# A change to a kernel

A Trainium2 kernel in Tile for eight cores. Each change is traced through the code before it is run; then its result is given, and at the end why.

## The inputs

From the reference program:

~~~python
kernel_name = 'mk_seq_postln_d1_jaxref_r4_d4c86f'
_drawn_inputs = setup_float32
def setup_float32(seed: int=0):
    np.random.seed(seed)
    _w = jnp.asarray
    def _L0_attn_setup():
        import jax, jax.numpy as jnp
        import numpy as np
        B, T, D = (2, 512, 1024)
        H = 32
        HKV = 1
        HD = D // H
        key = jax.random.key(0)
        ks = jax.random.split(key, 9)
        s = lambda fan_in: 1.0 / np.sqrt(fan_in)
        return {'x': jax.random.normal(ks[0], (B, T, D), dtype=jnp.float32), 'wq_w': jax.random.normal(ks[1], (H * HD, D), dtype=jnp.float32) * s(D), 'wq_b': jax.random.normal(ks[2], (H * HD,), dtype=jnp.float32) * 0.02, 'wk_w': jax.random.normal(ks[3], (HKV * HD, D), dtype=jnp.float32) * s(D), 'wk_b': jax.random.normal(ks[4], (HKV * HD,), dtype=jnp.float32) * 0.02, 'wv_w': jax.random.normal(ks[5], (HKV * HD, D), dtype=jnp.float32) * s(D), 'wv_b': jax.random.normal(ks[6], (HKV * HD,), dtype=jnp.float32) * 0.02, 'wo_w': jax.random.normal(ks[7], (D, H * HD), dtype=jnp.float32) * s(H * HD), 'wo_b': jax.random.normal(ks[8], (D,), dtype=jnp.float32) * 0.02}
    _L0_attn_in = _L0_attn_setup()
    def _L0_ffn_setup():
        import jax, jax.numpy as jnp
        import numpy as np
        FP8_MAX = 448.0
        EPS = 1e-12
        key = jax.random.key(0)
        kx, kw = jax.random.split(key)
        x = jax.random.normal(kx, (8, 512, 1024), dtype=jnp.float32)
        weight = jax.random.normal(kw, (1024, 1024), dtype=jnp.float32) * 0.02
        return {'x': x, 'weight': weight}
    _L0_ffn_in = _L0_ffn_setup()
    _d = {'L0_attn_x': _L0_attn_in['x'], 'L0_attn_wq_w': _L0_attn_in['wq_w'], 'L0_attn_wq_b': _L0_attn_in['wq_b'], 'L0_attn_wk_w': _L0_attn_in['wk_w'], 'L0_attn_wk_b': _L0_attn_in['wk_b'], 'L0_attn_wv_w': _L0_attn_in['wv_w'], 'L0_attn_wv_b': _L0_attn_in['wv_b'], 'L0_attn_wo_w': _L0_attn_in['wo_w'], 'L0_attn_wo_b': _L0_attn_in['wo_b'], 'L0_ffn_weight': _L0_ffn_in['weight']}
    _x0 = _d['L0_attn_x']
    _d['L0_attn_x'] = jax.random.normal(jax.random.fold_in(jax.random.key(0), 1), (2, 2048, 1024), dtype=_x0.dtype)
    del _x0
    return _d
def setup_float32(seed=0):
    import zlib
    import numpy as np
    out = dict(_drawn_inputs(seed))
    spreads = {}
    factors = {'L0_attn_wq_b': 31.818, 'L0_attn_wk_b': 64.0, 'L0_attn_wo_b': 3.015}
    for name, (base, spread) in spreads.items():
        noise = np.random.default_rng([zlib.crc32(name.encode()), seed]).standard_normal(out[name].shape)
        drawn = base * np.exp(spread * noise) if base else spread * noise
        out[name] = jnp.asarray(drawn.astype(out[name].dtype))
    for name, factor in factors.items():
        out[name] = (out[name] * factor).astype(out[name].dtype)
    return out
def setup_inputs():
    return {k: jnp.asarray(v).astype(jnp.bfloat16) for k, v in setup_float32(0).items()}
~~~

## The kernel

This version passes the check below.

~~~python
from concourse import bass, mybir
from concourse.libnrt import PhysicalAddress, get_dma_mask_from_physical
from concourse.replica_groups import logical_to_physical_core_id
BF = mybir.dt.bfloat16
F32 = mybir.dt.float32
ACTF = mybir.ActivationFunctionType
ALU = mybir.AluOpType
ENG = mybir.EngineType
AX = mybir.AxisListType
D, H, HD, NT = 1024, 32, 32, 512
EPS = 1e-5
PE_NS = 1 / 1.95
TILES = [3, 1, 0, 2]
ALL8 = [list(range(8))]
def input_shard_spec():
    eight = ("core_a", "core_b", "hbm")
    return {"L0_attn_x": ("core_a", None, None),
            "L0_attn_wo_w": (None, eight)}
def kernel(tc, ins, outs):
    nc = tc.nc
    PSUM = bass.MemoryType.PSUM
    with tc.tile_pool(name="const", bufs=1) as cp, \
         tc.tile_pool(name="pt", bufs=5) as ptp, \
         tc.tile_pool(name="work", bufs=2) as wp, \
         tc.tile_pool(name="ps_s", bufs=2, space=PSUM) as ps_s, \
         tc.tile_pool(name="ps_a", bufs=1, space=PSUM) as ps_a, \
         tc.tile_pool(name="ps_m", bufs=1, space=PSUM) as ps_m, \
         tc.manual_schedule(engines={ENG.PE, ENG.Activation, ENG.DVE, ENG.Pool, ENG.SP}):
        body(tc, nc, ins, outs[0], cp, ptp, wp, ps_s, ps_a, ps_m)
def body(tc, nc, ins, out, cp, ptp, wp, ps_s, ps_a, ps_m):
    startup = tc.tile_pool(name="startup", bufs=1)
    sp = startup.__enter__()
    x = ins["L0_attn_x"]
    wq, bq = ins["L0_attn_wq_w"], ins["L0_attn_wq_b"]
    wk, bk = ins["L0_attn_wk_w"], ins["L0_attn_wk_b"]
    wv, bv = ins["L0_attn_wv_w"], ins["L0_attn_wv_b"]
    wo, bo = ins["L0_attn_wo_w"], ins["L0_attn_wo_b"]
    wf = ins["L0_ffn_weight"]
    def after(dma, dep, why):
        tc.add_manual_dep(dma.ins, dep.ins.name,
                          mybir.DependencyInfo(mybir.DependencyClass.Sync, mybir.DependencyReason.DATA), reason=why)
    pid_s = nc.sync.partition_id()
    c_s = nc.sync.snap(pid_s % 4)
    wkvn = sp.tile([64, D], BF, name="wkvn")
    nc.scalar.dma_start(out=wkvn[0:32, :], in_=wk[:, :])
    nc.scalar.dma_start(out=wkvn[32:64, :], in_=wv[:, :])
    xr = x[0].rearrange("(j c) d -> c j d", c=4)
    xnat = sp.tile([128, 4, D], BF, name="xnat")
    for a in range(4):
        nc.sync.dma_start(out=xnat[:, a, :],
                          in_=xr[bass.ds(c_s, 1), a * 128:(a + 1) * 128, :].rearrange("o j d -> (o j) d"))
    wqn = sp.tile([128, 3, D], BF, name="wqn")
    nc.sync.dma_start(out=wqn[:, 0:2, :], in_=wq[0:256, :].rearrange("(h p) d -> p h d", p=128))
    nc.sync.dma_start(out=wqn[:, 2, :], in_=wq[bass.ds(pid_s * 128, 128), :])
    bnat = sp.tile([32, 128], BF, name="bnat")
    ident = cp.tile([128, 128], BF, name="ident")
    ones = cp.tile([128, 512], BF, name="ones")
    nc.vector.memset(ones[:], 1.0)
    nc.vector.memset(ident[:], 1.0)
    nc.vector.memset(bnat[:], 0.0)
    row = lambda b: b[:].rearrange("(o p) -> o p", o=1)
    nc.scalar.dma_start(out=bnat[16:17, 0:32], in_=row(bk))
    nc.scalar.dma_start(out=bnat[16:17, 32:64], in_=row(bv))
    nc.scalar.dma_start(out=bnat[0:8, :], in_=bq[:].rearrange("(h p) -> h p", p=128))
    nc.scalar.dma_start(out=bnat[8:16, :], in_=bo[:].rearrange("(h p) -> h p", p=128))
    nc.scalar.preload_act_table_set("natural_log_exp_and_others")
    nc.gpsimd.affine_select(out=ident[:], in_=ident[:], pattern=[[-1, 128]], compare_op=ALU.is_equal,
                            fill=0.0, base=0, channel_multiplier=1)
    m4 = sp.tile([32, 4, 128], BF, name="m4")
    nc.vector.memset(m4[:], 1.0)
    nc.gpsimd.affine_select(out=m4[:].rearrange("j c (e i) -> j c e i", e=4),
                            in_=m4[:].rearrange("j c (e i) -> j c e i", e=4),
                            pattern=[[1, 4], [-1, 4], [-4, 32]], compare_op=ALU.is_ge,
                            fill=0.0, base=0, channel_multiplier=4)
    pd = [cp.tile([128, 4, 4, 4, 128], BF, name=f"pd{i}") for i in range(2)]
    def zero_pd(eng, i):
        for e in range(1, 4):
            eng.memset(pd[i][:, e, :, :, 0:32 * e], 0.0)
    zero_pd(nc.gpsimd, 0)
    pid_v = nc.vector.partition_id()
    c_v = nc.vector.snap(pid_v % 4)
    b_v = nc.vector.snap(pid_v // 4)
    msel = sp.tile([32, 128], BF, name="msel")
    nc.vector.tensor_copy(msel[:], m4[:, bass.ds(c_v, 1), :].rearrange("j o p -> j (o p)"))
    warm = ps_s.tile([128, 512], F32, name="warm", tag="s")
    def warmup(n):
        for i in range(n):
            nc.tensor.matmul(warm[:], ones[:, 0:128], ones[:], start=True, stop=True)
    warmup(8)
    wkvT = sp.tile([128, 8, 64], BF, name="wkvT")
    biasT = cp.tile([128, 32], F32, name="biasT")
    mask = cp.tile([128, 32], BF, name="mask")
    pt = ps_a.tile([128, 8, 64], BF, name="tpa", tag="a")
    for d in range(8):
        nc.tensor.transpose(pt[:, d, :], wkvn[:, d * 128:(d + 1) * 128], ident[0:64, 0:64])
    nc.vector.tensor_copy(wkvT[:], pt[:])
    warmup(4)
    xT = sp.tile([128, 8, NT], BF, name="xT")
    kvl = sp.tile([64, NT], BF, name="kvl")
    pkv = ps_m.tile([64, 512], F32, name="pkv", tag="m")
    tps = []
    def kv_mm(a):
        cs = slice(a * 128, (a + 1) * 128)
        for d in range(8):
            nc.tensor.matmul(pkv[:, cs], wkvT[:, d, :], xT[:, d, cs], start=(d == 0), stop=(d == 7))
    tp1 = ps_s.tile([128, 3, 8, 128], BF, name="tp", tag="s")
    tp2 = None
    for a in range(4):
        if a == 3:
            tp2 = ps_s.tile([128, 3, 8, 128], BF, name="tp2", tag="s")
        pt = tp1[:, a, :, :] if a < 3 else tp2[:, 0, :, :]
        for d in range(8):
            nc.tensor.transpose(pt[:, d, :], xnat[:, a, d * 128:(d + 1) * 128], ident[:])
        cs = slice(a * 128, (a + 1) * 128)
        nc.vector.tensor_copy(xT[:, 0:5, cs], pt[:, 0:5, :])
        nc.scalar.copy(xT[:, 5:8, cs], pt[:, 5:8, :])
        if a:
            kv_mm(a - 1)
        else:
            warmup(4)
        if a == 3:
            pt = ps_a.tile([128, 64], BF, name="tpb", tag="a")
            nc.tensor.transpose(pt[:, 0:32], bnat[:], ident[0:32, 0:32])
            nc.tensor.transpose(pt[:, 32:64], msel[:], ident[0:32, 0:32])
            nc.vector.tensor_copy(biasT[:], pt[:, 0:32])
            nc.vector.tensor_copy(mask[:], pt[:, 32:64])
    kv_mm(3)
    kv_evac = nc.vector.tensor_scalar(kvl[:], pkv[:], biasT[0:64, 16:17], None, op0=ALU.add)
    wqTl = sp.tile([128, 3, 8, 128], BF, name="wqTl")
    tq = [ps_a.tile([128, 8, 128], BF, name="tpq", tag="a")[:], tp2[:, 1, :, :], tp2[:, 2, :, :]]
    for k in (0, 2, 1):
        for d in range(8):
            nc.tensor.transpose(tq[k][:, d, :], wqn[:, k, d * 128:(d + 1) * 128], ident[:])
        (nc.scalar.copy if k == 1 else nc.vector.tensor_copy)(wqTl[:, k, :, :], tq[k])
    wqT = sp.tile([128, 8, 8, 128], BF, name="wqT")
    kva = sp.tile([64, 8, NT], BF, name="kva")
    with tc.collective(replica_groups=ALL8, shared_outs=[wqT[:], kva[:]], sems=2) as cc:
        s0, s1 = cc.sems
        i0 = cc.remote_dma_broadcast_einops(kva[:], kvl[:], remote_sem=s0, repeat="R p f -> S p R f")
        i1 = cc.remote_dma_broadcast_einops(wqT[:].rearrange("p r d h -> p r (d h)"),
                                            wqTl[:, 2, :, :].rearrange("p d h -> p (d h)"),
                                            remote_sem=s1, repeat="R p f -> S p R f")
        cc.wait_inc(s0, i0, acquire=[kva[:]])
        cc.wait_inc(s1, i1, acquire=[wqT[:]])
    qT = cp.tile([128, 8, NT], BF, name="qT")
    xbT = cp.tile([128, 8, NT], BF, name="xbT")
    kT = cp.tile([128, 16, 4, 32], BF, name="kT")
    vT = sp.tile([32, 16, 4, 32], BF, name="vT")
    vv = cp.tile([128, 16, 33], BF, name="vv")
    nc.vector.memset(vv[:, :, 32:33], 1.0)
    def pieces(mms, per, hold):
        out_, cur, cols, first = [], [], 0, True
        for i, (c, f) in enumerate(mms):
            cur.append(f)
            cols += c
            if cols >= per or i == len(mms) - 1:
                lastp = i == len(mms) - 1
                out_.append((cols * PE_NS, first, hold if lastp else 0, (lambda fs=cur: [f() for f in fs])))
                cur, cols, first = [], 0, False
        return out_
    def run(items):
        for it in items:
            it[3]()
    tail = [None]
    def mtile(shape, dtype, name):
        if tail[0] is None:
            return ps_m.tile(shape, dtype, name=name, tag="m")
        tail[0] += 1
        return (ps_m, ps_s, ps_s)[tail[0] % 3].tile(shape, dtype, name=name, tag="mss"[tail[0] % 3])
    def wq_l(h, d):
        return wqTl[:, h, d, :] if h < 2 else wqT[:, h, d, :]
    def qa_items(h0, nh, alt=False):
        st = {}
        cs = slice(TILES[0] * 128, TILES[0] * 128 + 128)
        def mm(k, d):
            if k == 0 and d == 0:
                st["pq"] = ps_a.tile([128, nh, 128], F32, name="pq", tag="a") if alt else mtile([128, nh, 128], F32, "pq")
            nc.tensor.matmul(st["pq"][:, k, :], wq_l(h0 + k, d), xT[:, d, cs], start=(d == 0), stop=(d == 7))
            if k == nh - 1 and d == 7:
                nc.vector.tensor_tensor(qT[:, h0:h0 + nh, cs], st["pq"][:],
                                        biasT[:, h0:h0 + nh].unsqueeze(2).to_broadcast([128, nh, 128]), op=ALU.add)
        return pieces([(128, lambda k=k, d=d: mm(k, d)) for k in range(nh) for d in range(8)], 512, 600)
    def qb_items(h):
        st = {}
        lo, hi = (0, 384) if TILES[0] == 3 else (128, 512)
        def mm(d):
            if d == 0:
                st["pq"] = mtile([128, 384], F32, "pq")
            nc.tensor.matmul(st["pq"][:], wq_l(h, d), xT[:, d, lo:hi], start=(d == 0), stop=(d == 7))
            if d == 7:
                nc.vector.tensor_scalar(qT[:, h, lo:hi], st["pq"][:], biasT[:, h:h + 1], None, op0=ALU.add)
        return pieces([(384, lambda d=d: mm(d)) for d in range(8)], 384, 600)
    woT = cp.tile([128, 8, D], BF, name="woT")
    def wo_items():
        st = {}
        def tr(d):
            if d == 0:
                st["p"] = mtile([128, 8, 128], BF, "tpo")
            nc.tensor.transpose(st["p"][:, d, :], won[:, d, :], ident[:])
            if d == 7:
                woS = sp.tile([128, D], BF, name="woS")
                woC = sp.tile([128, D], BF, name="woC")
                sm = sp.tile([128, 2], F32, name="wsum")
                nc.vector.tensor_copy(woS[:], st["p"][:].rearrange("p d h -> p (d h)"))
                nc.vector.reduce_sum(sm[:, 0:1], woS[:], axis=AX.X)
                nc.vector.tensor_scalar(sm[:, 1:2], sm[:, 0:1], 1.0 / D, None, op0=ALU.mult)
                nc.vector.tensor_scalar(woC[:], woS[:], sm[:, 1:2], None, op0=ALU.subtract)
                with tc.collective(replica_groups=ALL8, shared_outs=[woT[:]], sems=1) as cc:
                    (recv,) = cc.sems
                    inc = cc.remote_dma_broadcast_einops(woT[:], woC[:], remote_sem=recv, repeat="R p f -> S p R f")
                    cc.wait_inc(recv, inc, acquire=[woT[:]])
        return pieces([(128, lambda d=d: tr(d)) for d in range(8)], 512, 900)
    def xmean_pre(eng=None):
        for o in range(8):
            nc.gpsimd.tensor_scalar(xbT[:, o, :], xT[:, o, :], biasT[:, 8 + o:9 + o], None, op0=ALU.add)
        xs = sp.tile([128, NT], F32, name="xs")
        nc.gpsimd.tensor_tensor(xs[:], xbT[:, 0, :], xbT[:, 1, :], op=ALU.add)
        for o in range(2, 8):
            nc.gpsimd.tensor_tensor(xs[:], xs[:], xbT[:, o, :], op=ALU.add)
        xs16 = sp.tile([128, 2, NT], BF, name="xs16")
        nc.gpsimd.tensor_copy(xs16[:, 0, :], xs[:])
        nc.gpsimd.tensor_tensor(xs16[:, 1, :], xs[:], xs16[:, 0, :], op=ALU.subtract)
        return xs16
    def xmean_items():
        def f():
            p = mtile([128, 512], F32, "pk")
            for k in range(2):
                nc.tensor.matmul(p[:], ones[:, 0:128], xs16[:, k, :], start=(k == 0), stop=(k == 1))
            xm = sp.tile([128, NT], BF, name="xm")
            nc.vector.tensor_scalar(xm[:], p[:], 1.0 / D, None, op0=ALU.mult)
            for o in range(8):
                nc.gpsimd.tensor_tensor(xbT[:, o, :], xbT[:, o, :], xm[:], op=ALU.subtract)
        return [(525.0, True, 900, f)]
    delayed = []
    now = [0]
    def delay(n, f):
        delayed.append((now[0] + n, f))
    def post_items(t, A):
        last = t == TILES[-1]
        qs = slice(t * 128, (t + 1) * 128)
        st = {}
        hsplit = 6 if last else 8
        def tr(h):
            if h == 0:
                st["AT"] = wp.tile([128, 8, 128], BF, name="AT", tag="AT")
            if h in (0, hsplit):
                st["h0"] = h
                st["p"] = mtile([128, 8, 128], BF, "tpt")
            nc.tensor.transpose(st["p"][:, h - st["h0"], :], A[:, h * 128:(h + 1) * 128], ident[:])
            if h in (hsplit - 1, 7):
                nc.vector.tensor_copy(st["AT"][:, st["h0"]:h + 1, :], st["p"][:, 0:h + 1 - st["h0"], :])
        def wom(ob, k, h, h0, h1):
            o = ob * 4 + k
            if k == 0 and h == h0:
                st["p"] = mtile([128, 4, 128], F32, "pk")
                if ob == 0 and h1 == 8:
                    st["hT"] = wp.tile([128, 8, 128], BF, name="hT", tag="hT")
                    st["hs"] = wp.tile([128, 8, 128], BF, name="hs", tag="hs")
            nc.tensor.matmul(st["p"][:, k, :], woT[:, h, o * 128:(o + 1) * 128], st["AT"][:, h, :],
                             start=(h == h0), stop=(h == h1 - 1))
            if k == 3 and h == h1 - 1:
                os = slice(ob * 4, ob * 4 + 4)
                if h1 < 8:
                    if ob == 0:
                        st["hP"] = cp.tile([128, 8, 128], F32, name="hP")
                    nc.vector.tensor_tensor(st["hP"][:, os, :], st["p"][:], xbT[:, os, qs], op=ALU.add)
                    return
                hT, hs = st["hT"], st["hs"]
                nc.vector.tensor_tensor(hT[:, os, :], st["p"][:], st["hP"][:, os, :] if last else xbT[:, os, qs],
                                        op=ALU.add)
                if last:
                    nc.scalar.activation(hs[:, os, :], hT[:, os, :], ACTF.Square)
                else:
                    nc.gpsimd.tensor_tensor(hs[:, os, :], hT[:, os, :], hT[:, os, :], op=ALU.mult)
        def half(n, i):
            hT = st["hT"]
            if i == 0:
                st["p%d" % n] = mtile([128, 512], F32, "pk")
                if n == 0:
                    if not last:
                        st["u"] = wp.tile([128, D], F32, name="u", tag="u")
                    st["bs"] = wp.tile([128, 2, 6], F32, name="bs", tag="bs")
                    st["s"] = wp.tile([128, 8], F32, name="sm", tag="sm")
            p = st["p%d" % n]
            if i < 8:
                nc.tensor.matmul(p[:], hT[:, i, :], wfn[:, i, n * 512:(n + 1) * 512],
                                 start=(i == 0), stop=False, skip_group_check=True)
            else:
                d = i - 8
                nc.tensor.matmul(p[:, d * 128:(d + 1) * 128], hT[:, 4 * n + d, :], ident[:],
                                 start=False, stop=(d == 3), skip_group_check=True)
            if i == 11:
                if last:
                    nc.vector.bn_stats(st["bs"][:, n, :], p[:])
                else:
                    us = st["u"][:, n * 512:(n + 1) * 512]
                    nc.vector.tensor_copy(us, p[:])
                    nc.vector.bn_stats(st["bs"][:, n, :], us)
        def stats():
            ps = mtile([128, 1], F32, "pst")
            for d in range(8):
                nc.tensor.matmul(ps[:], st["hs"][:, d, :], ones[:, 0:1], start=(d == 0), stop=(d == 7))
            nc.vector.tensor_scalar(st["s"][:, 0:1], ps[:], 1.0 / D, EPS, op0=ALU.mult, op1=ALU.add)
        def fin():
            s = st["s"]
            mv = wp.tile([128, 2], F32, name="mv", tag="mv")
            nc.vector.bn_aggr(mv[:], st["bs"][:])
            nc.vector.scalar_tensor_tensor(s[:, 1:2], s[:, 0:1], EPS, mv[:, 1:2], op0=ALU.mult, op1=ALU.add)
            def act():
                nc.scalar.activation(s[:, 2:3], s[:, 1:2], ACTF.Ln)
                nc.scalar.activation(s[:, 3:4], s[:, 2:3], ACTF.Exp, scale=-0.5)
                y = wp.tile([128, D], BF, name="y", tag="y")
                if last:
                    nc.vector.scalar_tensor_tensor(s[:, 4:5], mv[:, 0:1], -1.0, s[:, 3:4], op0=ALU.mult, op1=ALU.mult)
                    nc.vector.tensor_scalar(y[:, 0:512], st["p0"][:], mv[:, 0:1], s[:, 3:4],
                                            op0=ALU.subtract, op1=ALU.mult)
                    nc.scalar.activation(y[:, 512:1024], st["p1"][:], ACTF.Identity, bias=s[:, 4:5], scale=s[:, 3:4])
                    send(y, t * 128, 2)
                else:
                    nc.vector.tensor_scalar(y[:], st["u"][:], mv[:, 0:1], s[:, 3:4], op0=ALU.subtract, op1=ALU.mult)
                    send(y, t * 128, 1)
            delay(0 if last else 2, act)
        trs = lambda h0, h1: pieces([(128, lambda h=h: tr(h)) for h in range(h0, h1)], 512, 600)
        wos = lambda ob, h0, h1: pieces([(128, lambda k=k, h=h: wom(ob, k, h, h0, h1)) for k in range(4)
                                         for h in range(h0, h1)], 512, 700)
        ffn = lambda n: pieces([(512 if i < 8 else 128, lambda i=i: half(n, i)) for i in range(12)], 512, 1300)
        if last:
            early = trs(0, 6) + wos(0, 0, 6) + wos(1, 0, 6)
            order = [(0, 0, 4), (1, 0, 4), (0, 4, 12), (1, 4, 12)]
            ff = [(0.0, False, 0, lambda n=n, a=a, b=b: [half(n, i) for i in range(a, b)]) for n, a, b in order]
            return early, trs(6, 8) + wos(0, 6, 8) + wos(1, 6, 8) + ff + [(0.0, False, 0, stats), (0.0, False, 0, fin)]
        return [], (trs(0, 8) + wos(0, 0, 8) + wos(1, 0, 8) + ffn(0) + [(8 * 25.0, True, 400, stats)] + ffn(1)
                    + [(0.0, False, 0, fin)])
    sender = {}
    def open_sends():
        late = sender["pool"] = tc.tile_pool(name="late", bufs=1)
        lp = late.__enter__()
        land = []
        for i, t in enumerate(TILES):
            if i < 2:
                land.append(nc.dram_tensor(f"land{i}", [8, 128, D], BF)[:].rearrange("r p d -> p r d"))
            else:
                land.append(lp.tile([128, 8, D], BF, name=f"ya{i}")[:])
        sender["land"] = land
        sender["cm"] = tc.collective(replica_groups=ALL8, shared_outs=land, sems=len(TILES) + 1)
        sender["cc"] = sender["cm"].__enter__()
        sender["n"] = 0
        sender["sem"] = 0
    def close_sends():
        sender["cm"].__exit__(None, None, None)
        sender["pool"].__exit__(None, None, None)
    def send(y, j0, parts):
        if not sender:
            startup.__exit__(None, None, None)
            open_sends()
        cc, i = sender["cc"], sender["n"]
        sender["n"] += 1
        w = D // parts
        land = [(sender["land"][i][:, :, k * w:(k + 1) * w], y[:, k * w:(k + 1) * w]) for k in range(parts)]
        sems = [cc.sems[sender["sem"] + k] for k in range(parts)]
        sender["sem"] += parts
        for arm in tc.SwitchCoreId([ENG.Pool]):
            rank = arm.logical % 8
            phys = [logical_to_physical_core_id(arm.logical - rank + r, arm.node_id_4, trn_type="TRN2")
                    for r in range(8)]
            masks = [get_dma_mask_from_physical(phys[r], phys[0]) for r in range(8)]
            if rank:
                to = PhysicalAddress.from_phys(phys[0], node_id=arm.node_id_4)
                for (ya, yy), recv in zip(land, sems):
                    cc.remote_dma(ya[:, rank, :], yy, remote_sem=recv, pid=to.pnc, routing_id=to.rid,
                                  dma_engine_mask=masks[rank])
            else:
                if i == 0:
                    cc.wait_entry_barrier(synchronizes=[land[0][0]])
                for (ya, _), recv in zip(land, sems):
                    cc.wait_inc(recv, sum(bin(m).count("1") for m in masks[1:]), acquire=[ya])
        with tc.If(pid_s == 0):
            o = [out[b].rearrange("(j c) d -> j c d", c=4)[j0:j0 + 128, :, :] for b in range(2)]
            for k, (ya, yy) in enumerate(land):
                nc.sync.dma_start(out=o[0][:, 0:1, k * w:(k + 1) * w], in_=yy.unsqueeze(1))
            for k, (ya, yy) in enumerate(land):
                nc.sync.dma_start(out=o[0][:, 1:4, k * w:(k + 1) * w], in_=ya[:, 1:4, :])
                nc.sync.dma_start(out=o[1][:, :, k * w:(k + 1) * w], in_=ya[:, 4:8, :])
    def spread(dst, p0, n0, n1):
        src = kva[p0:p0 + 32, bass.ds(b_v * 4, 4), n0 * 32:n1 * 32].rearrange("p e (n i) -> p n e i", i=32)
        return nc.vector.tensor_copy(dst[:, n0:n1, :, :], src)
    spreads = [spread(kT[32 * g:32 * g + 32], 0, 0, 2) for g in range(4)]
    first_spread = spreads[0]
    run(qa_items(0, 2))
    for g in range(4):
        spread(kT[32 * g:32 * g + 32], 0, 2, 16)
    spread(vT[:], 32, 0, 16)
    wfn = cp.tile([128, 8, D], BF, name="wfn")
    won = sp.tile([128, 8, 128], BF, name="won")
    dma = nc.sync.dma_start(out=won[:], in_=wo[:, :].rearrange("(k p) c -> p k c", p=128))
    after(dma, first_spread, "let the exchanges go first")
    for i in range(4):
        nc.sync.dma_start(out=wfn[:, 2 * i:2 * i + 2, :],
                          in_=wf[256 * i:256 * (i + 1), :].rearrange("(k p) n -> p k n", p=128))
    zero_pd(nc.gpsimd, 1)
    xs16 = xmean_pre()
    units = []
    avgroups = []
    def full_units(t, o):
        ids = []
        for m in range(2 * t):
            ids.append([])
            for g in range(4):
                ids[-1].append(len(units))
                units.append(dict(kind=("f",), t=t, g=g, w=512, hg=2 * o + 1,
                                  mm=[(2 * m + k, 2 * o, 2, t * 128, 128, k * 256) for k in range(2)]))
        return ids
    pdn = [0]
    def diag_units(t, pr):
        buf = pdn[0] % 2
        pdn[0] += 1
        ids = {}
        for e, parts in ((0, ((0, 0),)), (1, ((1, 0),)), (2, ((2, 0), (3, 256)))):
            for g in range(4):
                for ee, _ in parts:
                    ids.setdefault(ee, []).append(len(units))
                units.append(dict(kind=("d", e, buf, pr, t), t=t, g=g, w=[512, 384, 384][e], hg=4 * pr + 3,
                                  parts=parts,
                                  mm=[(4 * t + ee, 4 * pr, 4, t * 128 + 32 * ee, 128 - 32 * ee, off)
                                      for ee, off in parts]))
        return buf, ids
    for t in TILES:
        for pr in range(2):
            o = 2 * pr
            f0 = full_units(t, o)
            buf, dg = diag_units(t, pr)
            f1 = full_units(t, o + 1)
            for oo, fu in ((o, f0), (o + 1, f1)):
                seq = []
                df = [("d", e, buf, dg[e]) for e in range(4)]
                ff = [("f", m, fu[m]) for m in range(2 * t)]
                seq = ff + df if oo == o else df + ff
                for i, q in enumerate(seq):
                    avgroups.append(dict(t=t, o=oo, q=q, first=i == 0, last=i == len(seq) - 1,
                                         need=max(q[-1])))
    triples = [list(range(i, min(i + 3, len(units)))) for i in range(0, len(units), 3)]
    def emit_s(tr):
        s = ps_s.tile([128, 3, 512], F32, name="s", tag="s")
        for k in range(2):
            for si, ui in enumerate(tr):
                U = units[ui]
                if k < len(U["mm"]):
                    kb, h0, nh, q0, w, off = U["mm"][k]
                    g = U["g"]
                    nc.tensor.matmul(s[:, si, off:off + nh * w], kT[32 * g:32 * g + 32, kb, :, :].rearrange("p c i -> p (c i)"),
                                     qT[32 * g:32 * g + 32, h0:h0 + nh, q0:q0 + w], start=True, stop=True)
        return s
    SC = float(HD) ** -0.5
    masks = []
    def emit_exp(tr, s):
        p = None
        ns = 0.0
        i = 0
        while i < len(tr):
            U = units[tr[i]]
            j = i
            while j < len(tr) and units[tr[j]]["kind"] == U["kind"]:
                j += 1
            if U["kind"][0] == "f":
                if p is None:
                    p = ptp.tile([128, 3, 512], BF, name="p", tag="p")
                nc.scalar.activation(p[:, i:j, :], s[:, i:j, :], ACTF.Exp, scale=SC)
                for a in range(i, j):
                    units[tr[a]]["loc"] = (p, a)
                ns += (j - i) * 512 / 1.2 + 51
            else:
                buf = U["kind"][2]
                g0 = U["g"]
                for ee, off in U["parts"]:
                    w = 128 - 32 * ee
                    dst = pd[buf][:, ee, g0:g0 + j - i, :, :]
                    nc.scalar.activation(dst[:, :, :, 32 * ee:128],
                                         s[:, i:j, off:off + 4 * w].rearrange("p n (h q) -> p n h q", h=4),
                                         ACTF.Exp, scale=SC)
                    dm = dst[:, :, :, 32 * ee:32 * ee + 32].rearrange("p n h q -> p (n h) q")
                    masks.append((dm, 4 * (j - i)))
                    ns += (j - i) * 4 * w / 1.2 + 51
            i = j
        return ns
    avt = {}
    At = {}
    posts = {}
    def emit_av(G):
        t, o = G["t"], G["o"]
        if G["first"]:
            avt[0] = ps_a.tile([128, 8, 33], F32, name="av", tag="a")
            if o == 0:
                At[t] = wp.tile([128, D], BF, name="A", tag="A")
        a = avt[0]
        q = G["q"]
        lst = []
        if q[0] == "f":
            for k in range(2):
                for g in range(4):
                    p, sl = units[q[2][g]]["loc"]
                    for hl in range(2):
                        lst.append((hl * 4 + g, 2 * q[1] + k, p[:, sl, (k * 2 + hl) * 128:(k * 2 + hl) * 128 + 128]))
        else:
            e, buf = q[1], q[2]
            for g in range(4):
                for hl in range(2):
                    lst.append((hl * 4 + g, 4 * t + e, pd[buf][:, e, g, (o % 2) * 2 + hl, :]))
        for i, (h, kb, lhs) in enumerate(lst):
            nc.tensor.matmul(a[:, h, :], lhs, vv[:, kb, :], start=G["first"] and i == 0, stop=G["last"],
                             skip_group_check=True)
        if G["last"]:
            rc = wp.tile([128, 8], F32, name="rc", tag="rc")
            nc.vector.reciprocal(rc[:], a[:, :, 32])
            nc.vector.tensor_tensor(At[t][:, o * 256:(o + 1) * 256].rearrange("p (h e) -> p h e", e=32), a[:, :, 0:32],
                                    rc[:].unsqueeze(2).to_broadcast([128, 8, 32]), op=ALU.mult)
            if o == 2:
                posts[t] = post_items(t, At[t])
                fill.extend(posts[t][0])
            if o == 3:
                fill.extend(posts[t][1])
        return len(lst) * 25.0
    fill = []
    qdone = {TILES[0]: 1}
    def qmark(t, h):
        def f():
            qdone[t] = h
        return (0.0, False, 0, f)
    fill.extend(qa_items(2, 2) + [qmark(TILES[0], 3)] + qa_items(4, 4) + [qmark(TILES[0], 7)])
    fill.extend(wo_items())
    for h in range(8):
        fill.extend(qb_items(h) + [qmark(-1, h)])
        if h == 2:
            fill.extend(xmean_items())
    clk = dict(pe=0.0, dve=0.0, misc=0.0, av=0.0)
    def on_dve(ready, cost):
        clk["dve"] = max(clk["dve"], ready) + cost
        return clk["dve"]
    def do_fill(it):
        c, need, hold, f = it
        if need:
            clk["pe"] = max(clk["pe"], clk["misc"])
        f()
        clk["pe"] += c
        if hold:
            clk["misc"] = on_dve(clk["pe"] + 250, min(hold, 650)) + 100
            clk["dve"] += max(0, hold - 650)
    def need_q(tr):
        for u in tr:
            t, h = units[u]["t"], units[u]["hg"]
            while qdone.get(t if t == TILES[0] else -1, -1) < h:
                do_fill(fill.pop(0))
    N = len(triples)
    stiles = {0: emit_s(triples[0]), 1: emit_s(triples[1])}
    pv = ps_m.tile([128, 16, 32], BF, name="pv", tag="m")
    for n in range(16):
        nc.tensor.transpose(pv[:, n, :], vT[:, n, :, :].rearrange("p c i -> p (c i)"), ident[0:32, 0:32])
    nc.vector.tensor_copy(vv[:, :, 0:32], pv[:])
    act_end = 500.0
    sready = {0: 0.0, 1: 400.0}
    clk["pe"] = 1800.0
    avq = list(avgroups)
    tof = {}
    pready = {}
    def av_start(G):
        if any(u not in pready for u in G["q"][-1]):
            return None
        r = max(pready[u] for u in G["q"][-1])
        return max(r, clk["av"]) if G["first"] else r
    def do_av():
        G = avq.pop(0)
        clk["pe"] = max(clk["pe"], av_start(G))
        clk["pe"] += emit_av(G)
        if G["last"]:
            clk["av"] = on_dve(clk["pe"] + 250, 500) + 100
    for t in range(N):
        now[0] = t
        tr = triples[t]
        for u in tr:
            tof[u] = t
        if any(units[u]["kind"][0] == "f" for u in tr):
            while len({tof[u] for G in avq if G["q"][0] == "f" for u in G["q"][-1] if u in tof and tof[u] != t}) >= 5:
                do_av()
        act_end = max(act_end, sready[t] + 230) + emit_exp(tr, stiles.pop(t))
        for f in [f for k, f in delayed if k <= t]:
            f()
        delayed[:] = [(k, f) for k, f in delayed if k > t]
        limit = act_end + 750
        while True:
            G = avq[0] if avq else None
            st = av_start(G) if G else None
            late = st is not None and min(G["q"][-1]) <= (triples[t - 2][-1] if t >= 2 else -1)
            can_av = st is not None and st <= clk["pe"] + 60 and clk["pe"] + 400 <= limit
            can_fill = bool(fill) and not (fill[0][1] and clk["misc"] > clk["pe"] + 60) and clk["pe"] + fill[0][0] <= limit
            if can_av and (late or not can_fill):
                do_av()
            elif can_fill:
                do_fill(fill.pop(0))
            else:
                nxt = [v for v in (st, clk["misc"] if fill else None) if v is not None and clk["pe"] < v < act_end - 300]
                if not nxt:
                    break
                clk["pe"] = min(nxt)
        done = act_end + 200
        for dm, n in masks:
            nc.vector.tensor_tensor(dm, dm, mask[:].unsqueeze(1).to_broadcast([128, n, 32]), op=ALU.mult)
            done = on_dve(act_end + 150, 70 + n * 17) + 100
        masks.clear()
        for u in tr:
            pready[u] = done
        if t + 2 < N:
            need_q(triples[t + 2])
            clk["pe"] = max(clk["pe"], act_end + 150) + 108
            stiles[t + 2] = emit_s(triples[t + 2])
            clk["pe"] += 263
            sready[t + 2] = clk["pe"]
            clk["pe"] += 108
    while avq:
        emit_av(avq.pop(0))
    tail[0] = 0
    while fill or delayed:
        if fill:
            fill.pop(0)[3]()
        now[0] += 1
        for f in [f for k, f in delayed if k <= now[0]]:
            f()
        delayed[:] = [(k, f) for k, f in delayed if k > now[0]]
    close_sends()
~~~

## The check

Each version is built for the chip and then run in the instruction-level simulator with its race detector on. The run must end, and the outputs must be finite and agree with the reference within bounds. A version can fail by a data race, a semaphore race, a deadlock, NaN or inf, wrong values, a read of memory that it has not written, or a refusal by the build. The simulator fills memory that was never written with NaN and refuses most reads of bytes that still belong to an earlier tile. Tile gives a tile its slot at its first write; tiles of one tag take their slots in the order in which the code first writes them, while other ready work may be reordered; a deadlock over slots is found when the kernel is built.

## Change 1, to the kernel above

~~~diff
--- before.py
+++ after.py
@@ -12,6 +12,8 @@
 PE_NS = 1 / 1.95
 TILES = [3, 1, 0, 2]
 ALL8 = [list(range(8))]
+NEG = -1e30
+SAFE_SCORE = 60.0
 def input_shard_spec():
     eight = ("core_a", "core_b", "hbm")
     return {"L0_attn_x": ("core_a", None, None),
@@ -54,7 +56,12 @@
     nc.sync.dma_start(out=wqn[:, 2, :], in_=wq[bass.ds(pid_s * 128, 128), :])
     bnat = sp.tile([32, 128], BF, name="bnat")
     ident = cp.tile([128, 128], BF, name="ident")
-    ones = cp.tile([128, 512], BF, name="ones")
+    hsel = cp.tile([128, 4], BF, name="hsel")
+    nrm = cp.tile([128, 16], F32, name="nrm")
+    nc.vector.memset(hsel[:], 0.0)
+    for g in range(4):
+        nc.vector.memset(hsel[32 * g:32 * g + 32, g:g + 1], 1.0)
+    ones = cp.tile([128, 128], BF, name="ones")
     nc.vector.memset(ones[:], 1.0)
     nc.vector.memset(ident[:], 1.0)
     nc.vector.memset(bnat[:], 0.0)
@@ -85,7 +92,8 @@
     warm = ps_s.tile([128, 512], F32, name="warm", tag="s")
     def warmup(n):
         for i in range(n):
-            nc.tensor.matmul(warm[:], ones[:, 0:128], ones[:], start=True, stop=True)
+            for k in range(4):
+                nc.tensor.matmul(warm[:, k * 128:(k + 1) * 128], ones[:], ones[:], start=True, stop=True)
     warmup(8)
     wkvT = sp.tile([128, 8, 64], BF, name="wkvT")
     biasT = cp.tile([128, 32], F32, name="biasT")
@@ -262,7 +270,7 @@
                 os = slice(ob * 4, ob * 4 + 4)
                 if h1 < 8:
                     if ob == 0:
-                        st["hP"] = cp.tile([128, 8, 128], F32, name="hP")
+                        st["hP"] = sender["lp"].tile([128, 8, 128], F32, name="hP")
                     nc.vector.tensor_tensor(st["hP"][:, os, :], st["p"][:], xbT[:, os, qs], op=ALU.add)
                     return
                 hT, hs = st["hT"], st["hs"]
@@ -334,7 +342,7 @@
     sender = {}
     def open_sends():
         late = sender["pool"] = tc.tile_pool(name="late", bufs=1)
-        lp = late.__enter__()
+        lp = sender["lp"] = late.__enter__()
         land = []
         for i, t in enumerate(TILES):
             if i < 2:
@@ -509,28 +517,147 @@
             nc.tensor.matmul(a[:, h, :], lhs, vv[:, kb, :], start=G["first"] and i == 0, stop=G["last"],
                              skip_group_check=True)
         if G["last"]:
-            rc = wp.tile([128, 8], F32, name="rc", tag="rc")
-            nc.vector.reciprocal(rc[:], a[:, :, 32])
-            nc.vector.tensor_tensor(At[t][:, o * 256:(o + 1) * 256].rearrange("p (h e) -> p h e", e=32), a[:, :, 0:32],
-                                    rc[:].unsqueeze(2).to_broadcast([128, 8, 32]), op=ALU.mult)
+            evac_av(t, o, a)
+            last = t == TILES[-1]
             if o == 2:
                 posts[t] = post_items(t, At[t])
-                fill.extend(posts[t][0])
+                if last:
+                    guard(t, (0, 1, 2))
+                    fill.extend(posts[t][0])
             if o == 3:
+                guard(t, (3,) if last else (0, 1, 2, 3))
                 fill.extend(posts[t][1])
         return len(lst) * 25.0
+    def evac_av(t, o, a):
+        rc = wp.tile([128, 8], F32, name="rc", tag="rc")
+        nc.vector.reciprocal(rc[:], a[:, :, 32])
+        nc.vector.tensor_tensor(At[t][:, o * 256:(o + 1) * 256].rearrange("p (h e) -> p h e", e=32), a[:, :, 0:32],
+                                rc[:].unsqueeze(2).to_broadcast([128, 8, 32]), op=ALU.mult)
+    def norm_items(c, src, n):
+        st = {}
+        def sq():
+            st["s"] = wp.tile([128, 512], BF, name="sq", tag="sq")
+            nc.gpsimd.tensor_tensor(st["s"][:, 0:n], src, src, op=ALU.mult)
+        def mm():
+            p = mtile([128, n // 32], F32, "nps")
+            for i in range(n // 128):
+                nc.tensor.matmul(p[:, 4 * i:4 * i + 4], st["s"][:, i * 128:(i + 1) * 128], hsel[:],
+                                 start=True, stop=True)
+            nc.vector.reduce_max(nrm[:, c:c + 1], p[:], axis=AX.X)
+        return (0.0, False, 0, sq), (n // 128 * 25.0, True, 150, mm)
+    flags = {}
+    def flag_items(key, lo, hi):
+        def f():
+            r = wp.tile([128, 2], F32, name="nr", tag="nr")
+            rb = wp.tile([128, 2], BF, name="nrb", tag="nrb")
+            nc.vector.reduce_max(r[:, 0:1], nrm[:, 0:4], axis=AX.X)
+            nc.vector.reduce_max(r[:, 1:2], nrm[:, lo:hi], axis=AX.X)
+            nc.vector.tensor_scalar(rb[:], r[:], 1.03, None, op0=ALU.mult)
+            p = mtile([1, 2, 128], F32, "nps")
+            for i in range(2):
+                nc.tensor.matmul(p[:, i, :], rb[:, i:i + 1], ident[:], start=True, stop=True)
+            m = wp.tile([1, 4], F32, name="nm", tag="nm")
+            fl = cp.tile([1, 1], mybir.dt.int32, name="flag" + key)
+            nc.vector.reduce_max(m[:, 0:2], p[:], axis=AX.X)
+            nc.vector.tensor_tensor(m[:, 2:3], m[:, 0:1], m[:, 1:2], op=ALU.mult)
+            nc.vector.tensor_scalar(m[:, 3:4], m[:, 2:3], SAFE_SCORE * SAFE_SCORE * HD, None, op0=ALU.is_gt)
+            nc.vector.tensor_copy(fl[:], m[:, 3:4])
+            flags[key] = fl
+        return [(300.0, True, 500, f)]
+    regs = {}
+    def guard(t, octets):
+        key = "a" if t == TILES[0] else "b"
+        if key not in regs:
+            while key not in flags:
+                do_fill(fill.pop(0))
+            regs[key] = nc.values_load(flags[key][0:1, 0:1], engines=(ENG.PE, ENG.Activation, ENG.DVE),
+                                       min_val=0, max_val=1)
+        with tc.If(regs[key] == 1):
+            exact(t, octets)
+    def exact(t, octets):
+        qs = slice(t * 128, (t + 1) * 128)
+        mn = wp.tile([128, 4, 128], BF, name="mn", tag="mn", bufs=1)
+        nc.vector.memset(mn[:], 0.0)
+        for e in range(4):
+            if e:
+                nc.vector.memset(mn[:, e, 0:32 * e], NEG)
+            nc.vector.tensor_scalar(mn[:, e, 32 * e:32 * e + 32], mask[:], -1.0, -NEG, op0=ALU.add, op1=ALU.mult)
+        mx = wp.tile([128, 4, 32], F32, name="mx", tag="mx", bufs=1)
+        nc.vector.memset(mx[:], 0.0)
+        for h in range(8 * octets[0], 8 * octets[-1] + 8):
+            g = slice(32 * (h % 4), 32 * (h % 4) + 32)
+            for ch in range(t + 1):
+                p = ps_m.tile([128, 4, 128], F32, name="xs", tag="m")
+                nc.tensor.matmul(p[:], qT[g, h // 4, qs], kT[g, 4 * ch:4 * ch + 4, :, :].rearrange("p n c i -> p n (c i)"),
+                                 start=True, stop=ch < t, skip_group_check=True)
+                if ch == t:
+                    for e in range(4):
+                        nc.tensor.matmul(p[:, e, :], mn[:, e, :], ident[:], start=False, stop=e == 3,
+                                         skip_group_check=True)
+                nc.vector.reduce_max(mx[:, ch, h:h + 1], p[:].rearrange("p e k -> p (e k)"), axis=AX.X)
+        for ch in range(1, t + 1):
+            nc.vector.tensor_tensor(mx[:, 0, :], mx[:, 0, :], mx[:, ch, :], op=ALU.max)
+        negm = wp.tile([128, 32], BF, name="negm", tag="negm", bufs=1)
+        mT = wp.tile([128, 128], BF, name="mT", tag="mT", bufs=1)
+        nc.vector.tensor_scalar(negm[:], mx[:, 0, :], -1.0, None, op0=ALU.mult)
+        nc.vector.memset(mT[:], 0.0)
+        p = ps_m.tile([32, 128], BF, name="xm", tag="m")
+        nc.tensor.transpose(p[:], negm[:], ident[:])
+        nc.vector.tensor_copy(mT[0:32, :], p[:])
+        for o in octets:
+            a = ps_a.tile([128, 8, 33], F32, name="xa", tag="a")
+            for m in range(2 * t + 2):
+                for g in range(4):
+                    p = ps_m.tile([128, 2, 2, 128], F32, name="xp", tag="m")
+                    for k in range(2):
+                        nc.tensor.matmul(p[:, k, :, :], kT[32 * g:32 * g + 32, 2 * m + k, :, :].rearrange("p c i -> p (c i)"),
+                                         qT[32 * g:32 * g + 32, 2 * o:2 * o + 2, qs], start=k == 0, stop=False,
+                                         skip_group_check=True)
+                    for k in range(2):
+                        for hl in range(2):
+                            h = (2 * o + hl) * 4 + g
+                            nc.tensor.matmul(p[:, k, hl, :], ident[:, h:h + 1].to_broadcast([128, 128]), mT[:],
+                                             start=False, stop=False, skip_group_check=True)
+                            e = 2 * m + k - 4 * t
+                            if e >= 0:
+                                nc.tensor.matmul(p[:, k, hl, :], ident[:], mn[:, e, :], start=False, stop=False,
+                                                 skip_group_check=True)
+                    px = wp.tile([128, 4, 128], BF, name="px", tag="px")
+                    nc.scalar.activation(px[:], p[:].rearrange("p k h q -> p (k h) q"), ACTF.Exp, scale=SC)
+                    for k in range(2):
+                        for hl in range(2):
+                            nc.tensor.matmul(a[:, hl * 4 + g, :], px[:, 2 * k + hl, :], vv[:, 2 * m + k, :],
+                                             start=m == 0 and g == 0 and k == 0 and hl == 0, stop=m == 2 * t + 1,
+                                             skip_group_check=True)
+            evac_av(t, o, a)
     fill = []
     qdone = {TILES[0]: 1}
     def qmark(t, h):
         def f():
             qdone[t] = h
         return (0.0, False, 0, f)
+    t0 = slice(TILES[0] * 128, TILES[0] * 128 + 128)
+    kn = [norm_items(c, kT[:, 4 * c:4 * c + 4, :, :].rearrange("p n c i -> p (n c i)"), 512) for c in range(4)]
+    qn = [norm_items(4 + c, qT[:, 4 * c:4 * c + 4, t0], 512) for c in range(2)]
+    lo = 0 if TILES[0] == 3 else 128
+    rn = [norm_items(6 + h, qT[:, h, lo:lo + 384], 384) for h in range(8)]
     fill.extend(qa_items(2, 2) + [qmark(TILES[0], 3)] + qa_items(4, 4) + [qmark(TILES[0], 7)])
+    fill.extend([kn[0][0], kn[1][0]])
     fill.extend(wo_items())
+    fill.extend([kn[0][1], kn[1][1], kn[2][0], kn[3][0]])
     for h in range(8):
         fill.extend(qb_items(h) + [qmark(-1, h)])
+        if h == 0:
+            fill.extend([kn[2][1], kn[3][1], qn[0][0], qn[1][0]])
+        if h == 1:
+            fill.extend([qn[0][1], qn[1][1]] + flag_items("a", 4, 6))
         if h == 2:
             fill.extend(xmean_items())
+        fill.append(rn[h][0])
+        if h:
+            fill.append(rn[h - 1][1])
+    fill.append(rn[7][1])
+    fill.extend(flag_items("b", 6, 14))
     clk = dict(pe=0.0, dve=0.0, misc=0.0, av=0.0)
     def on_dve(ready, cost):
         clk["dve"] = max(clk["dve"], ready) + cost
~~~

### Trace

1. The hunks in order.
 - Constants NEG and SAFE_SCORE are added.
 - `ones` shrinks to [128,128]; `hsel`, `nrm` join pool `const`.
 - `warmup` writes `warm` in four 128-column pieces.
 - `hP` moves from `cp` to the `late` pool, and `lp` is kept in `sender`.
 - `emit_av` calls `evac_av` and `guard`.
 - `norm_items` and `flag_items` are new (tags sq, nr, nrb, nm; PSUM via `mtile`).
 - `guard` loads a flag into PE, Activation and DVE registers and opens `tc.If`; inside, `exact` allocates `ps_m` tag "m", `ps_a` tag "a" and `wp` tags mn, mx, negm, mT, px.
 - `fill` gains norm and flag items.

2. Do other readers of `ones` exceed 128 columns? `xmean_items` reads `ones[:, 0:128]`, and `stats` reads `ones[:, 0:1]`. Both fit. `warm` is never evacuated, so its four start=True pieces in one bank lose nothing.

3. Is `sender["lp"]` set before `hP`? `hP` arises in `wos` of tile 2, queued after the posts of tiles 3, 1 and 0. Fill is popped from the front, so the first `send` has long been triggered by `fin` of tile 3 with a two-step delay. `late` then holds 2 x 16384 + 4096 bytes, less than the startup pool it follows. Closed.

4. Space, in bytes per partition with 32-byte padding.
 - `const`: ident 256, hsel 32, nrm 64, ones 256, pd 32768, biasT 128, mask 64, qT 8192, xbT 8192, kT 4096, vv 1056, woT 16384, wfn 16384, two flags 64: 87936.
 - `startup`: wkvn 2048, xnat 8192, wqn 6144, bnat 256, m4 1024, msel 256, wkvT 1024, xT 8192, kvl 1024, wqTl 6144, wqT 16384, kva 8192, vT 4096, won, woS and woC 6144, wsum 32, xs 2048, xs16 2048, xm 1024: 74272.
 - `pt`: 15360.
 - `work`: AT, hT, hs 12288, u 8192, bs 128, sm and mv 128, y 4096, A 4096, rc 64, sq 2048, nr, nrb and nm 192, mn 1024, mx 512, negm 64, mT 256, px 2048: 35136.
 - Sum 212704. The Trainium skill's SBUF page gives about 208 KiB usable. It fits by about 100 bytes on the printed tiles.

5. Norm operands. `sq` runs on GpSimd with SBUF operands only, legal since GpSimd cannot touch PSUM. `mm` writes [128,16], [128,16] or [128,12] with start=True on disjoint columns; a later start clears bits, not data, and nothing accumulates, as the PSUM page of the Trainium skill says. Column coverage: kT columns 0-3, qn 4-5, rn 6-13; flag a reads 0:4 and 4:6, flag b 0:4 and 6:14. Each is written earlier in the fill order. Closed.

6. Can tag "sq" (two buffers) cycle? After `qn[0][0]`, `qn[1][0]` comes `rn[0][0]`, the third outstanding tile, so Pool waits for `qn[0][1]`'s matmul. PE reaches it after `qb_items(1)`, which reads qT's inputs and no later Pool product. PE advances, so Pool is released.

7. `exact` arithmetic. (mask - 1) x 1e30 gives 0 or -1e30. `xs` and `xp` are 2048 bytes, one bank each. The engines used are PE, Activation and DVE, the same three that load the register. `ident[:, h:h+1].to_broadcast` picks row h of mT. Values are sound if the branch is ever taken.

8. What else holds `ps_m` tag "m" when `guard` is called? `ps_m` has bufs=1, and until `tail[0]` is set every `mtile` is tag "m". Fill groups are cut by `pieces`: `qb_items` gives 8 pieces, `wos(ob, 0, 8)` 8 pieces, `ffn` 9 pieces, `trs(0, 8)` 2. The tile is first written in the first piece and evacuated by DVE in the last. The main loop chooses between `do_av()` and `do_fill(fill.pop(0))` piece by piece, and `late` puts an AV group ahead even of a ready piece. So an AV group can run between two pieces of one fill group.

9. Does `guard` finish the open group first? Its only popping line is `while key not in flags: do_fill(fill.pop(0))`, which stops as soon as the flag exists. For key b it is skipped once `regs` has it. No line tests `fill[0][1]` or completes a half-done group.

10. Consequence of a mid-group guard. PE order would be: first pieces into `pk` (tag "m"), then the If with `xs` (tag "m"), then the remaining pieces of `pk`. `xs` needs the one slot; the slot is freed only after the later matmuls and their DVE evacuation; those stand behind the If on PE under `tc.manual_schedule`. That is a cycle. It does not depend on the flag at run time, because the body is emitted either way.

11. Does a guard land mid-group? Units: tile 3 has 120, tile 1 56, tile 0 24, tile 2 88; 96 triples.
 - Tile 0 spans only 8 triples, near 9 to 10 us of exp. The post of tile 1 was queued just before it: about 0.5 + 4.2 + 4.7 us of PE work plus roughly 0.95 us of hold per group, sharing PE with score matmuls at about 480 ns per triple. It cannot be finished when tile 0's octet 3 closes, so that guard finds a backlog.
 - Tile 2's octet 3 includes units 272-287, the last of which is marked in `pready` after the last inner loop, so its guard runs in `while avq: emit_av(...)`, when `early` (14 pieces, queued a few triples earlier) is likely part done.
 - A backlog alone does not decide it: `not can_fill` also favours AV at group boundaries, where the slot is free. Most positions inside wos and ffn are interior, however, and there are five guard calls.

12. The `ps_a` side: `evac_av` reads the old "av" before `xa` is written, and the next "av" comes after. No cycle there. `u`, `hT` and other `wp` tags are not allocated in `exact`; px, mn, mx, mT are its own.

13. Weighing. Space is narrow but fits, and operands are legal. The strongest fault is the single "m" slot held by a half-issued fill group while the If body asks for it, with no line that drains the group. It depends on the model clock, yet five guards with a backlog at several of them make at least one interior hit likely. The forecast is a slot deadlock found at build time; a pass would require every guard to fall on a group boundary.

Verdict before the run: it deadlocks (chance of passing: 25 in 100).

### Result

The version deadlocked.

~~~text
concourse.bass_interp.DeadlockException: Deadlock detected!
Tile xs_1603 (needed by I-1591, BassTileConditionalBlock from kernel.py::575) is waiting for a slot of tag 'm' of pool 'ps_m' (bufs=1); all of that tag's slots are held by pq_1545.
If the tiles on a line above must be live at the same time, raise bufs= for their tag or give some of them another tag.
Core 0, ins I-3933, InstMatmult from kernel.py::197 deadlocked waiting for instruction I-1591, BassTileConditionalBlock from kernel.py::575 to start in instruction I-3933
Core 0, ins I-3934, InstMatmult from kernel.py::197 deadlocked waiting for instruction I-3933, InstMatmult from kernel.py::197 to start in instruction I-3934
Core 0, ins I-3936, InstMatmult from kernel.py::458 deadlocked waiting for instruction I-3934, InstMatmult from kernel.py::197 to start in instruction I-3936
Core 0, ins I-3937, InstMatmult from kernel.py::458 deadlocked waiting for instruction I-3936, InstMatmult from kernel.py::458 to start in instruction I-3937
Core 0, ins I-3938, InstMatmult from kernel.py::458 deadlocked waiting for instruction I-3937, InstMatmult from kernel.py::458 to start in instruction I-3938
Core 0, ins I-3940, InstMatmult from kernel.py::458 deadlocked waiting for instruction I-3936, InstMatmult from /op
~~~

## Trying a fix

Steps 8 to 10 hold: `xs_1603`, wanted by the If at line 575, waits while `pq_1545` keeps the one "m" slot; its next matmul I-3933, line 197 in `qb_items`, waits for that If. Every guard must first finish the open group; the PSUM pools already fill all eight banks.

~~~diff
--- before.py
+++ after.py
@@ -573,4 +573,6 @@
             regs[key] = nc.values_load(flags[key][0:1, 0:1], engines=(ENG.PE, ENG.Activation, ENG.DVE),
                                        min_val=0, max_val=1)
+        while fill and not fill[0][1]:
+            do_fill(fill.pop(0))
         with tc.If(regs[key] == 1):
             exact(t, octets)
~~~

Only a group's first piece carries True in its second field, so the loop stops once the open group is evacuated; this covers all five guards. Marks, squares and `fin` are popped too, harmlessly: `fin` takes no PSUM tile and delays its `act`, and the last tile's False `ff` items come after the last guard. What remains is a possible fault in the conditional body that the deadlock hid. Chance of passing: 77 in 100.

The patched version deadlocked.

~~~text
concourse.bass_interp.DeadlockException: Deadlock detected!
Tile A_6926 (needed by I-7089, InstTensorTensor from kernel.py::534) is waiting for a slot of tag 'A' (without tag= or offset=, a tile's tag is its name) of pool 'work' (bufs=2); all of that tag's slots are held by A_3955, A_5847.
Tile av_7101 (needed by I-7102, InstMatmult from kernel.py::517) is waiting for a slot of tag 'a' of pool 'ps_a' (bufs=1); all of that tag's slots are held by av_6925.
If the tiles on a line above must be live at the same time, raise bufs= for their tag or give some of them another tag.
Core 0, ins I-7103, InstMatmult from kernel.py::517 deadlocked waiting for instruction I-7102, InstMatmult from kernel.py::517 to start in instruction I-7103
Core 0, ins I-7104, InstMatmult from kernel.py::517 deadlocked waiting for instruction I-7103, InstMatmult from kernel.py::517 to start in instruction I-7104
[cut]
~~~

### A second try, on top of the first

The first fault is gone; one it hid now shows. `A_6926`, first written at line 534, finds both slots held by `A_3955` and `A_5847`. By the numbers these are likely tiles 2, 1 and 0: the bodies emitted for tiles 3, 1 and 0 account for the gaps. The added norm and flag items lengthen `fill`, so tile 2's octet 0 comes up while tile 1's `trs`, the last readers of its `A`, still wait there. PE reaches them only after the next octet's matmuls, which want `av_7101`; `av_6925` stays held until the blocked evacuation. The message is cut after I-7104. A repair must emit the transposes of the `A` two tiles back before a third is opened. A third slot costs 2048 bytes where step 4 leaves about 100, so the order is mended.

~~~diff
--- before.py
+++ after.py
@@ -258,4 +258,6 @@
             if h in (hsplit - 1, 7):
                 nc.vector.tensor_copy(st["AT"][:, st["h0"]:h + 1, :], st["p"][:, 0:h + 1 - st["h0"], :])
+            if h == 7:
+                adone.add(t)
         def wom(ob, k, h, h0, h1):
             o = ob * 4 + k
@@ -493,8 +495,12 @@
     avt = {}
     At = {}
+    adone = set()
     posts = {}
     def emit_av(G):
         t, o = G["t"], G["o"]
         if G["first"]:
+            back = TILES.index(t) - 2
+            while o == 0 and back >= 0 and TILES[back] not in adone:
+                do_fill(fill.pop(0))
             avt[0] = ps_a.tile([128, 8, 33], F32, name="av", tag="a")
             if o == 0:
~~~

The tile two back has closed octet 3, so its transposes are in `fill` and the loop ends with its second slot's last reader emitted, at a group boundary. Tiles 0 and 2 are both covered. The pops reach at most one earlier `fin`, so two `u` slots suffice. The jump of `clk` may shift later AV groups, but the five-triple rule should still empty `pd` before reuse. A further hidden fault in the conditional bodies or the tail remains possible. Chance of passing: 66 in 100.

The patched version passed the check.

The run confirms that both reorderings together leave no deadlock; on a chip the patched version was not run. The patch cures both faults, with a little more order than needed: the drain before the If also pops marks, squares and a `fin`, and the drain before `avt[0]` pops whatever stands in `fill` ahead of the awaited transposes. AV groups may still run between the pieces of an open group; only the If may not. The second try leans on the five-triple rule for `pd`, but that rule counts only full groups and is not run for triples 59 to 65, which hold diagonal units alone. There it does not force tile 1's last diagonal groups out before tile 0 rewrites their buffer; only the model clock places them. Tile numbers in the second cause, and its blame on the added norm and flag items, were inferred; no run tested them. The drain before `avt[0]` was not tested without the drain in `guard`.

## Why change 1 failed

The rule is the slot rule of the messages together with PE's in-order issue under `manual_schedule`: what frees a slot must not be queued behind anything that waits for that slot, directly or through other instructions. A conditional body is emitted whatever its flag says.

Before the change the fill pieces ran in order and no If took tag "m" between them. For tag "A" no line protected the order; the model clock alone placed the transposes early enough.

On a chip. The build stops while the instructions are being ordered, so no program exists and nothing reaches a chip.

The trace in hindsight. The forecast was right about the first fault. Steps 8 to 10 decided it and hold.

Step 11 looked for the hits at tile 0's and tile 2's guards. The message places the first one earlier, at tile 3's guard with a `qb_items` group, not `pk`: all `qa_items` precede flag "a", and flag "b" follows every `qb_items`, so no later guard can meet an open `pq`.

Step 12 is false in "other `wp` tags are not allocated in `exact`": `exact` calls `evac_av`, which allocates `rc`; harmless, since it is consumed there. The step also did not follow tag "A" of `work` through the backlog that step 11 expected, and that is where the second deadlock lay.

The space sum of step 4 (212704, about 100 bytes spare) and the unit and piece counts of steps 8 and 11 recount correctly. Step 11's "spans only 8 triples" is loose: tile 0's 24 units are eight triples' worth, but as units 176 to 199 they touch nine triples, 58 to 66; nothing turns on it.

To carry over. When a conditional block that takes a single-buffered PSUM tag is inserted into a hand-ordered stream, check that no group cut into pieces still holds that tag at the insertion point, for each kind of group that can be open at each guard. When items are added to a work queue, check also that the last readers of every rotating buffer do not end up, on their engine, behind work that depends on getting its slot again.
